# A change to a kernel

A Trainium2 kernel in raw Bass. Each change is traced through the code before it is run; then its result is given, and at the end why.

## The inputs

From the reference program:

~~~python
kernel_name = 'mk_flamingo_gated_d1_seqx_r2_308a24'
~~~

The reference program's inputs, by name, type and shape:

~~~text
x: float32 [4, 1024, 512]
ctx_768: float32 [4, 2048, 384]
g_xattn: float32 [1]
g_ffn: float32 [1]
L0_xattn_Wq: float32 [512, 512]
L0_xattn_bq: float32 [512]
L0_xattn_Wk: float32 [384, 512]
L0_xattn_bk: float32 [512]
L0_xattn_Wv: float32 [384, 512]
L0_xattn_bv: float32 [512]
L0_xattn_Wo: float32 [512, 512]
L0_xattn_bo: float32 [512]
L0_ffn_ln_gamma: float32 [512]
L0_ffn_ln_beta: float32 [512]
L0_ffn_fc1_q: int32 [512, 2048]
L0_ffn_fc1_scales: float32 [4, 2048]
L0_ffn_fc1_bias: float32 [2048]
L0_ffn_fc2_q: int32 [2048, 512]
L0_ffn_fc2_scales: float32 [16, 512]
L0_ffn_fc2_bias: float32 [512]
~~~

## The kernel

This version passes the check below. Parts that the changes do not touch are left out, as marked.

~~~python
import itertools
import math
from contextlib import ExitStack
import concourse.bass as bass
from concourse import mybir
ALU = mybir.AluOpType
ACT = mybir.ActivationFunctionType
AX_X = mybir.AxisListType.X
F32 = mybir.dt.float32
F32R = mybir.dt.float32r
I32 = mybir.dt.int32
P = 128
BANK = 512
HEADS = 16
D = 32
# ... lines 16 to 21 stand in the diff
    eng.wait_ge(sem, value)
def wait_alone(eng, sem, value, passed):
# ... lines 24 to 30 left out
def run_steps(eng, step, total, unroll, first=1, last=0, tail=0):
    bodies = total // unroll
    for base in range(first):
        for slot in range(unroll):
            step(base, slot)
    with eng.Fori(first, bodies - last) as base:
        for slot in range(unroll):
# ... lines 38 to 40 left out
class Core:
    def __init__(self, nc, ctx):
        self.nc, self.ctx = nc, ctx
        self.ps = ctx.enter_context(nc.psum_tensor("ps", [P, 8, BANK], F32))
    def sb(self, ctx, name, shape, dt=F32):
        return ctx.enter_context(self.nc.sbuf_tensor(name, shape, dt))
    def sem(self, ctx, name):
        return ctx.enter_context(self.nc.semaphore(name))
# ... lines 49 to 56 left out
def project_inputs(k, A, H, x, wq, bq, qT_d, ctx_in, wk, bk, wv, bv, kT_d, v_d):
    nc, ps = k.nc, k.ps
    B, SQ, C = x.shape
    SK, CK = ctx_in.shape[1:]
    KTQ, KTC, MT, TT = C // P, CK // P, C // P, BANK // P
# ... lines 62 to 74 left out
    for j, (is_x, _) in enumerate(items):
        stored_by.append((stored_by[j - 2] if j >= 2 else 0) + (32 if is_x else 48))
    where = {item: j for j, item in enumerate(items)}
    with ExitStack() as ctx:
        sb = lambda name, shape, dt=F32: k.sb(ctx, "pi_" + name, shape, dt)
        sem = lambda name: k.sem(ctx, "pi_" + name)
        out_hi, out_lo, v_out = [None, None], [None, None], [None, None]
# ... lines 82 to 87 left out
        sums = [sb(name, [P, BANK]) for name in ("q_sq_sum", "k_sq_sum")]
        names = ("k", "v", "q")
        kt_of = {"k": KTC, "v": KTC, "q": KTQ}
        w_hi = {n: sb(f"w{n}_hi", [P, kt_of[n], C], F32R) for n in names}
        w_lo = {n: sb(f"w{n}_lo", [P, kt_of[n], C], F32R) for n in names}
# ... lines 93 to 100 left out
        x_in = [sb(f"x_in{i}", [P, TT, C]) for i in range(2)]
# ... lines 102 to 115 left out
        bias_in = sem("bias_in")
# ... lines 117 to 135 left out
        stored = H["inputs_stored"]
# ... lines 137 to 141 left out
        def _(pool):
# ... lines 143 to 157 left out
        def _(sp):
# ... lines 159 to 167 left out
            def store(j):
                is_x, i = items[j]
                chunks = (SQ if is_x else SK) // BANK
                batch, chunk, par = i // chunks, i % chunks, j % 2
# ... lines 172 to 212 left out
        def _(pe):
# ... lines 214 to 231 left out
            def project(j):
# ... lines 233 to 237 left out
                for n in ("q",) if is_x else ("k", "v"):
# ... lines 239 to 241 left out
                    for m in range(MT):
                        need(pe, left, n_out - 3)
                        cols = slice(P * m, P * (m + 1))
# ... lines 245 to 263 left out
        def _(act):
# ... lines 265 to 299 left out
        def _(dve):
            def split_weight(n):
                dve.wait_ge(w_rounded, names.index(n) + 1)
                hi = w_hi[n][:, :, :].bitcast(F32)
# ... lines 304 to 397 left out
def attend(k, A, H, T, shape, qT_d, kT_d, v_d, oT_d, sum_d, inv_d, w1_codes, fc1_q, w1_loaded, x, wo, bo, g_attn, g_ffn):
    nc, ps = k.nc, k.ps
    B, SQ, SK = shape
    N_HEADS = B * HEADS
    HALVES = SQ // BANK
    QT = BANK // P
    PER_HEAD = HALVES * QT
    BUFS = 3
    UNROLL = BUFS * PER_HEAD
    BODY = UNROLL // QT
    STEPS = N_HEADS * PER_HEAD
    UNITS = N_HEADS * HALVES
# ... lines 410 to 424 left out
    with ExitStack() as ctx:
        sb = lambda name, shape, dt=F32: k.sb(ctx, "at_" + name, shape, dt)
        sem = lambda name: k.sem(ctx, "at_" + name)
        k_stack, q_stack, v_head = H["k_stack"], H["q_stack"], H["v_head"]
# ... lines 429 to 446 left out
        score_done = sem("score_done")
# ... lines 448 to 457 left out
        pv_done = sem("pv_done")
        partial_done = sem("partial_done")
# ... lines 460 to 466 stand in the diff
        wo_loaded = sem("wo_loaded")
        wo_split = sem("wo_split")
        bias_in = sem("bias_in")
        bias_done = sem("bias_done")
        out_loaded = [sem(f"out_loaded{i}") for i in range(2)]
        out_divided = sem("out_divided")
        out_hi = sem("out_hi")
        out_lo = sem("out_lo")
        block = ctx.enter_context(nc.Block())
        EARLY = N_HEADS - HEADS
# ... lines 477 to 488 stand in the diff
                steps(eng, True)
            with eng.Else():
                steps(eng, False)
        @block.gpsimd
        def _(pool):
            def step(base, lane):
# ... lines 495 to 500 left out
                pool.tensor_tensor(gp_sum[lane % 2][:, :, :], pairs[:, 0:2, :], pairs[:, 2:4, :], ALU.add) \
                    .then_inc(gp_added, 1)
                for i in range(1, GP_ADDS):
                    pool.wait_ge(exp_done, KVT * unit + 2 * i + 4)
                    pool.wait_ge(gp_added, GP_ADDS * unit + i)
# ... lines 506 to 518 stand in the diff
            def lay_out_maxima(head, slot, half):
                unit = HALVES * head + half
                sp.wait_ge(split_done, SPLITS * (unit + 1))
                rows = q_stack[slot][PARTS:PARTS + 2, BANK * half:BANK * (half + 1)].bitcast(F32) \
                    .rearrange("w (t g r) -> w t g r", t=QT, g=P // D)
                for g in range(P // D):
                    block = turned[half][D * g:D * g + 2 * QT, :]
                    sp.dma_start(rows[:, :, g, :], block).then_inc(row_loaded[half], 16)
            def step(base, slot):
                if (n := at(base, slot, 0, BUFS, N_HEADS)) is not None and not (isinstance(n, int) and n < BUFS):
# ... lines 529 to 532 left out
                    for g in range(3):
# ... lines 534 to 536 left out
                        sp.dma_start(k_stack[slot][rows, :].bitcast(F32), kT_d[g % 2][r, :]) \
                            .then_inc(qk_loaded[slot], 16)
                    need(sp, pv_done, HALVES * (n - BUFS + 1))
# ... lines 540 to 562 stand in the diff
                        for i in range(3):
                            sp.dma_start(sum_d[i][bass.ds(n, 1), cols], result[half][D * (i + 1):D * (i + 1) + 1, :]) \
                                .then_inc(stored[half], 16)
                if (n := at(base, slot, 1, BUFS, N_HEADS)) is not None:
                    lay_out_maxima(n, (slot - 1) % BUFS, 0)
                    if isinstance(n, int) and n == N_HEADS - 1:
                        sp.wait_ge(inverted, 5)
                        sp.dma_start(by_partition(inv_d), early[:, 0, :]).then_inc(inv_stored, 16)
                        sp.wait_ge(tile_done, HALVES * KVT * (N_HEADS - 2))
                        load_outputs(0)
            def by_partition(sums):
                return sums[0:EARLY, :].rearrange("h n -> (h n)").rearrange("(p n) -> p n", p=P)
            def load_early_sums():
                for half in range(HALVES):
                    sp.wait_ge(stored[half], 64 * EARLY)
                for i in range(3):
                    sp.dma_start(early[:, i, :], by_partition(sum_d[i])).then_inc(sums_in, 16)
            def load_outputs(half):
# ... lines 581 to 591 stand in the diff
                heads = inv_d[0:HEADS, BANK * half:BANK * (half + 1)].rearrange("(k g) n -> g k n", g=P // D)
# ... lines 593 to 600 stand in the diff
            sp.dma_start(w1_codes[:, :, :], fc1_q.rearrange("(k p) n -> p k n", p=P)).then_inc(w1_loaded, 16)
# ... lines 602 to 608 stand in the diff
                if s is None:
                    return
                buf = slot // PER_HEAD
                rows = slice(P * (slot % PER_HEAD), P * (slot % PER_HEAD + 1))
# ... lines 613 to 618 left out
                if n % 2:
                    mm.then_inc(score_done, 1)
            def keys(base, slot, i):
# ... lines 622 to 626 left out
                if kv == 0:
                    pe.wait_ge(row_loaded[lane % HALVES], 64 * (BUFS * base + (slot - KEYS) // PER_HEAD + 1))
# ... lines 629 to 635 left out
            def spread_maxima(base, slot):
# ... lines 637 to 641 left out
                for t in range(QT):
                    cols = slice(P * t, P * (t + 1))
# ... lines 644 to 724 left out
        def _(pe):
# ... lines 726 to 728 left out
        def act_steps(act, clipping):
# ... lines 730 to 758 left out
            def gather(base, slot):
# ... lines 760 to 762 left out
                act.wait_ge(fold_done, unit + 1)
# ... lines 764 to 773 left out
                exps(base, slot, 2)
                exps(base, slot, 3)
# ... lines 776 to 789 stand in the diff
                dve.wait_ge(score_done, 2 * s + half + 1)
                dst = half_max[:, slot, half:half + 1]
# ... lines 792 to 798 left out
            def split_maxima(base, slot):
                if slot % QT != QT - 1 or at(base, slot, 0, UNROLL, STEPS) is None:
                    return
                unit, first = BODY * base + slot // QT, slot - (QT - 1)
# ... lines 803 to 805 left out
                dve.wait_ge(max_done, 2 * QT * (unit + 1))
                need(dve, split_done, n)
                if clipping:
# ... lines 809 to 812 left out
                    dve.tensor_scalar(neg[:, 0:QT], row_max[:, :], -1.0, None, ALU.mult).then_inc(split_done, 1)
# ... lines 814 to 846 left out
            def invert_early(n):
# ... lines 848 to 851 left out
                elif n < 5:
                    dve.wait_ge(inverted, 2)
                    part = early[:, 0, P * (n - 2):P * (n - 1)]
# ... lines 855 to 870 left out
        def _(dve):
# ... lines 872 to 875 left out
            dve.tensor_scalar(T["ones_r"][:, :], A["ident"][:, :], 0.0, 1.0, ALU.mult, ALU.add).then_inc(bias_done, 1)
            dve.tensor_scalar(T["bias"][:, :].rearrange("p (a n) -> p a n", n=P), spread, 0.0, None, ALU.mult) \
                .then_inc(bias_done, 1)
            by_path(dve, dve_steps)
            dve.wait_ge(wo_split, 2)
# ... lines 881 to 886 stand in the diff
                    need(dve, out_lo, n - 1)
                    dve.tensor_tensor(tile, first_outputs(half, 0)[:, kt, :], first_outputs(half, 1)[:, kt, :], ALU.mult) \
                        .then_inc(out_divided, 1)
                    dve.wait_ge(out_divided, n + 1)
                    dve.tensor_copy(T["oT_hi"][half][:, kt, :], tile).then_inc(out_hi, 1)
                    dve.wait_ge(out_hi, n + 1)
                    dve.tensor_tensor(T["oT_lo"][half][:, kt, :], tile, T["oT_hi"][half][:, kt, :].bitcast(F32),
                                      ALU.subtract).then_inc(out_lo, 1)
def restore_weight(dve, temp, codes, scales, restored):
    dve.scalar_tensor_tensor(temp, codes, -ZERO_POINT, scales, ALU.add, ALU.mult).then_inc(restored, 1)
def second_norm_roots(act, A, small, tiles, end, root):
# ... lines 898 to 900 left out
    act.activation(A["root2"][:, tiles], small[:, 4, :], ACT.Sqrt, bias=A["eps"][:, 0:1]).then_inc(root, 1)
def second_norm_coefs(dve, A, small, tiles, end, root):
    dve.tensor_copy(small[:, 0, :], A["mv_all"][:, tiles, 1]).then_inc(end, 1)
    dve.tensor_copy(A["mean1"][:, tiles], A["mv_all"][:, tiles, 0]).then_inc(end, 1)
# ... lines 905 to 910 left out
    dve.wait_ge(root, 2)
    dve.reciprocal(small[:, 5, :], A["root2"][:, tiles]).then_inc(end, 1)
# ... lines 913 to 919 stand in the diff
    CH = B * SQ // BANK
    STORED = CH - 2
    PER = SQ // BANK
    x_rows = x.rearrange("b (t p) c -> (b t) p c", p=P)
    gamma, beta, b1, b2 = ff_in
    F = w1.shape[2]
    SCALES = KT * F // P
    TURNED = [("s1_t", SCALES), ("gam", KT), ("bet", KT), ("b1_t", F // P)]
    AHEAD = 2
    with ExitStack() as ctx:
        sb = lambda name, shape, dt=F32: k.sb(ctx, "po_" + name, shape, dt)
        sem = lambda name: k.sem(ctx, "po_" + name)
        w_hi, w_lo, oT_hi, oT_lo = (T[name] for name in ("w_hi", "w_lo", "oT_hi", "oT_lo"))
        sums = sb("sums", [P, 3, HEADS * SQ // P])
        oT_in = [T["oT_in0"], T["oT_in1"]]
        inverse = [T["inverse0"], T["inverse1"]]
        x_in = [x_keep[0], x_keep[1], sb("x_in", [P, TT, C])]
        rows = sb("rows", [sum(n for _, n in TURNED), P])
        stats = sb("stats", [P, TT, 6])
        small = sb("small", [P, 6, TT * (CH - 1)])
        c_in = sem("c_in")
# ... lines 941 to 947 stand in the diff
        ohi_done = sem("ohi_done")
        olo_done = sem("olo_done")
        tanh_done = sem("tanh_done")
        gate_done = sem("gate_done")
        out_done = sem("out_done")
# ... lines 953 to 961 left out
        root = sem("root")
        block = ctx.enter_context(nc.Block())
# ... lines 964 to 970 stand in the diff
                        .then_inc(div_done, 1)
# ... lines 972 to 978 stand in the diff
                             .rearrange("(k p) n -> p k n", p=P)).then_inc(o_loaded[par], 16)
                if s == CH - PER:
                    sp.wait_ge(inverted, 3)
                    sp.dma_start(by_partition(inv_d), sums[:, 0, :]).then_inc(inv_stored, 16)
                if batch == B - 1:
                    sp.wait_ge(inv_stored, 16)
                heads = inv_d[HEADS * batch:HEADS * (batch + 1), cols].rearrange("(k g) n -> g k n", g=P // D)
                for g in range(P // D):
                    sp.dma_start(inverse[par][D * g:D * (g + 1), :, :], heads[g].partition_broadcast(D)) \
                        .then_inc(o_loaded[par], 16)
            def load_x(c):
# ... lines 990 to 992 left out
                    sp.wait_ge(stat_done, TT * (c - 2))
                sp.dma_start(x_in[i][:, :, :], x_rows[TT * c:TT * (c + 1)].rearrange("t p c -> p t c")) \
# ... lines 995 to 1002 stand in the diff
                                            *(v.rearrange("(m p) -> m p", p=P) for v in (gamma, beta, b1)))):
                sp.dma_start(rows[start:start + n, :], src).then_inc(scales_in, 16)
# ... lines 1005 to 1010 stand in the diff
                if 0 <= s - 1 < STORED:
                    sp.wait_ge(x1_done, TT * s)
                    sp.dma_start(x1_d[TT * (s - 1):TT * s].rearrange("t p c -> p t c"), x_in[(s - 1) % 3][:, :, :]) \
# ... lines 1014 to 1019 stand in the diff
        def _(pe):
            for c in range(1, CH):
                par = c % 2
                need(pe, ohi_done, KT * (c + 1 - AHEAD))
                need(pe, olo_done, KT * (c + 1 - AHEAD))
                for t in range(TT):
# ... lines 1026 to 1031 left out
                    pe.matmul(ps[:, 4 * par + t, :], T["ones_r"][:, :], T["bias"][:, :], start=False, stop=True) \
                        .then_inc(out_done, 1)
# ... lines 1034 to 1040 left out
        def _(act):
            act.wait_ge(T["gates_in"], 32)
            act.activation(A["tanhs"][:, :], T["gates"][:, :], ACT.Tanh).then_inc(tanh_done, 1)
            for s in range(AHEAD, CH):
                par = s % 2
# ... lines 1046 to 1052 stand in the diff
                    for name, n in TURNED:
                        act.copy(A[name][:, :], ps[:, 4, start:start + n]).then_inc(scales_done, 1)
                        start += n
            second_norm_roots(act, A, small, slice(0, TT * (CH - 1)), end, root)
        @block.vector
        def _(dve):
# ... lines 1059 to 1061 left out
            for s in range(1, CH + 1):
                par, c = s % 2, s - 1
                if AHEAD <= s < CH:
                    need(dve, out_done, TT * (s - 2))
# ... lines 1066 to 1072 stand in the diff
                    second_norm_coefs(dve, A, small, slice(0, TT * (CH - 1)), end, root)
                i = c % 3
                dve.wait_ge(x_loaded[i], 16 * (c // 3 + 1))
                for t in range(TT):
                    need(dve, out_done, TT * (c - 1) + t + 1)
                    dve.scalar_tensor_tensor(x_in[i][:, t, :], ps[:, 4 * (c % 2) + t, :], A["tanhs"][:, 0:1],
                                             x_in[i][:, t, :], ALU.mult, ALU.add).then_inc(x1_done, 1)
                if c == 0:
                    dve.wait_ge(w1_loaded, 16)
                cols = slice(F // CH * c, F // CH * (c + 1))
# ... lines 1083 to 1085 left out
                for t in range(TT):
                    dve.wait_ge(x1_done, TT * c + t + 1)
                    dve.bn_stats(stats[:, t, :], x_in[i][:, t, :]).then_inc(stat_done, 1)
# ... lines 1089 to 1091 left out
                if s == 2:
                    dve.wait_ge(sums_in, 48)
                    dve.tensor_tensor(sums[:, 0, :], sums[:, 0, :], sums[:, 1, :], ALU.add).then_inc(inverted, 1)
                    dve.wait_ge(inverted, 1)
                    dve.tensor_tensor(sums[:, 0, :], sums[:, 0, :], sums[:, 2, :], ALU.add).then_inc(inverted, 1)
                    dve.wait_ge(inverted, 2)
                    dve.reciprocal(sums[:, 0, :], sums[:, 0, :]).then_inc(inverted, 1)
                if s == 2:
                    dve.wait_ge(gate_done, 2)
# ... lines 1101 to 1107 stand in the diff
    F = w1.shape[2]
    FT = F // P
    CH = R // TT
# ... lines 1111 to 1118 stand in the diff
        sem = lambda name: k.sem(ctx, "ff_" + name)
        gam, bet, b1_t, b2_half, s1_t = A["gam"], A["bet"], A["b1_t"], A["b2_half"], A["s1_t"]
# ... lines 1121 to 1124 left out
        normed = sb("normed", [P, TT, C])
        h = [sb(f"h{i}", [P, BANK]) for i in range(2)]
        h_hi = [sb(f"h_hi{i}", [P, KT, BANK], F32R) for i in range(2)]
        h_lo = [sb(f"h_lo{i}", [P, KT, BANK], F32R) for i in range(2)]
# ... lines 1129 to 1135 stand in the diff
        passed = sem("passed")
        end = sem("end")
# ... lines 1138 to 1141 left out
        kept_done = sem("kept_done")
        base_done = sem("base_done")
# ... lines 1144 to 1154 left out
        out_done = sem("out_done")
# ... lines 1156 to 1168 left out
        def _(sp):
            def step(base, slot):
                c = 2 * base + slot
                sp.wait_ge(out_done, TT * c + TT)
                sp.dma_start(out_rows[bass.ds(row_tile(c), TT)].rearrange("t p c -> p t c"), x_in[slot][:, :, :]) \
                    .then_inc(out_stored[slot], 16)
                if not isinstance(c, int) or c + 2 < CH:
# ... lines 1176 to 1187 stand in the diff
        def turn(pe, c, kt, bank):
            pe.wait_ge(normed_done, TT * c + TT)
# ... lines 1190 to 1193 left out
        def _(pe):
            def step(base, slot):
                if (s := at(base, slot, 0, UNROLL, STEPS)) is not None:
                    f = slot % FT
                    if f == 0:
                        c = 2 * base + slot // FT
                        pe.wait_ge(hhi_done, KT * c + KT)
                        pe.wait_ge(hlo_done, KT * c + KT)
                    hi, lo = h_hi[slot // FT], h_lo[slot // FT]
                    c = next_chunk(base, slot)
                    for kt in range(KT):
                        if kt == 0:
                            need(pe, acc_done, s)
                            if TURN < f <= TURN + KT and c is not None:
                                pe.wait_ge(h_done, KT * c + f - TURN)
# ... lines 1209 to 1217 left out
                if (e := at(base, slot, LAG, UNROLL, STEPS)) is not None:
                    f = (slot - LAG) % FT
                    chunk = 2 * base + (slot - LAG) // FT
# ... lines 1221 to 1223 left out
                    for t in range(TT):
                        if f == 0:
                            need(pe, out_done, TT * (chunk - 1) + t + 1)
                        cols = slice(P * t, P * (t + 1))
# ... lines 1228 to 1244 left out
        def _(act):
            def step(base, slot):
                if (s := at(base, slot, 0, UNROLL, STEPS)) is not None:
                    f = slot % FT
                    act.wait_ge(first_done, KT * s + 1)
# ... lines 1250 to 1264 left out
                    act.activation(y_hi[f % 2][:, :], y[f % 2][:, :], ACT.Identity).then_inc(yhi_done, 1)
# ... lines 1266 to 1269 left out
            run_steps(act, step, STEPS, UNROLL, first=1, last=1)
        @block.gpsimd
# ... lines 1272 to 1280 stand in the diff
            def coefs(par, loads, c):
                need(dve, x_loaded[par], 16 * loads)
                need(dve, normed_done, TT * c)
                need(dve, kept_done, TT * c)
                for i, src in enumerate(("mean1", "norm12", "keep2")):
                    dve.tensor_copy(coef[:, i, :], A[src][:, bass.ds(row_tile(c), TT)]).then_inc(coef_done, 1)
            def norm(par, c, t):
# ... lines 1288 to 1290 left out
                dve.tensor_scalar(normed[:, t, :], x_in[par][:, t, :], coef[:, 0, t:t + 1], coef[:, 1, t:t + 1],
                                  ALU.subtract, ALU.mult).then_inc(normed_done, 1)
            def keep(par, c, t):
                dve.wait_ge(normed_done, TT * c + t + 1)
                dve.scalar_tensor_tensor(x_in[par][:, t, :], normed[:, t, :], coef[:, 2, t:t + 1],
                                         x_in[par][:, t, :], ALU.mult, ALU.add).then_inc(kept_done, 1)
            def restore(f):
                if f % GROUP == 0:
                    dve.wait_ge(w2_loaded[f // GROUP], 32)
# ... lines 1300 to 1305 left out
            def split_y(base, slot):
                if (s := at(base, slot, 1, UNROLL, STEPS)) is not None:
# ... lines 1308 to 1310 left out
                    dve.tensor_tensor(y_lo[f % 2][:, :], y[f % 2][:, :], y_hi[f % 2][:, :].bitcast(F32),
                                      ALU.subtract).then_inc(ylo_done, 1)
            def sum_first(s, f):
                for kt in range(1, KT):
                    dve.wait_ge(first_done, KT * s + kt + 1)
# ... lines 1316 to 1319 left out
                    dve.scalar_tensor_tensor(acc[f % 2][:, :], ps[:, 4 + kt, :], s1_t[:, FT * kt + f:FT * kt + f + 1],
                                             acc[f % 2][:, :], ALU.mult, ALU.add).then_inc(sum_done, 1)
            def split_h(par, c, kt):
                need(dve, first_done, FT * KT * (c - 1))
                dve.wait_ge(h_done, KT * c + kt + 1)
                dve.tensor_copy(h_hi[par][:, kt, :], h[kt % 2][:, :]).then_inc(hhi_done, 1)
                dve.wait_ge(hhi_done, KT * c + kt + 1)
                dve.tensor_tensor(h_lo[par][:, kt, :], h[kt % 2][:, :], h_hi[par][:, kt, :].bitcast(F32),
                                  ALU.subtract).then_inc(hlo_done, 1)
            def step(base, slot):
                split_y(base, slot)
                if (s := at(base, slot, 0, UNROLL, STEPS)) is not None:
                    f = slot % FT
                    pieces = pieces_at(f) if isinstance(s, int) and s < FT else []
                    for piece in pieces:
                        restore(piece)
# ... lines 1336 to 1341 stand in the diff
                    if c is not None:
                        par, loads = (slot // FT + 1) % 2, base + (slot // FT)
                        if f == COEFS:
                            coefs(par, loads, c)
                        if NORM <= f < NORM + TT:
                            norm(par, c, f - NORM)
                            keep(par, c, f - NORM)
                        if TURN <= f < TURN + KT:
                            split_h(par, c, f - TURN)
                if (slot - LAG) % FT == FT - 1 and at(base, slot, LAG, UNROLL, STEPS) is not None:
# ... lines 1352 to 1358 stand in the diff
            coefs(0, 0, 0)
            for t in range(TT):
# ... lines 1361 to 1376 stand in the diff
    SK = ctx_768.shape[1]
    F = fc1_q.shape[1]
    ROWS = B * SQ // P
    def dram(name, shape):
        return nc.dram_tensor(name, shape, F32, kind="Internal").ap()
# ... lines 1382 to 1384 left out
    oT_d = dram("oT", (B * C, SQ))
    sum_d = [dram(f"sums{i}", (B * HEADS, SQ)) for i in range(3)]
    inv_d = dram("inverse_sums", (B * HEADS, SQ))
    x1_d = dram("x1", (ROWS, P, C))
    with ExitStack() as ctx:
        k = Core(nc, ctx)
        A = {name: k.sb(ctx, name, shape, dt) for name, shape, dt in (
            ("ident", [P, P], F32), ("fold", [P, D], F32), ("clip_path", [1, 1], I32), ("clip_high", [P, 1], F32),
            ("clip_low", [P, 1], F32))}
        KEPT = (
            ("mean1", [P, ROWS]), ("root2", [P, ROWS]), ("norm12", [P, ROWS]), ("keep2", [P, ROWS]),
            ("half_gate", [P, 1]), ("tanhs", [P, 2]), ("eps", [P, 1]), ("mv_all", [P, ROWS, 2]),
            ("gam", [P, C // P]), ("bet", [P, C // P]), ("b1_t", [P, F // P]), ("s1_t", [P, C // P * F // P]),
            ("b2_half", [P, C]))
        SPARE = 3 * (SQ + SK + SK // P * D) - 2 * BANK // P * C - sum(math.prod(shape[1:]) for _, shape in KEPT)
        with ExitStack() as heads:
            H = {"q_stack": [k.sb(heads, f"q_stack{i}", [P, SQ], F32R) for i in range(3)],
                 "k_stack": [k.sb(heads, f"k_stack{i}", [P, SK], F32R) for i in range(3)],
                 "v_head": [k.sb(heads, f"v_head{i}", [P, SK // P, D]) for i in range(3)]}
        H |= {name: [k.sem(ctx, f"{name}{i}") for i in range(n)] for name, n in (
            ("qk_loaded", 3), ("v_loaded", 3), ("inputs_stored", 2))}
        H["ones_done"] = k.sem(ctx, "ones_done")
        H["reserved"] = C // P * F
        A |= {name: k.sb(ctx, name, shape) for name, shape in KEPT}
        x_keep = [k.sb(ctx, f"x_keep{i}", [P, BANK // P, C]) for i in range(2)]
        spare = k.sb(ctx, "spare", [P, SPARE])
        project_inputs(k, A, H, x, wq, bq, qT_d, ctx_768, wk, bk, wv, bv, kT_d, v_d)
        with ExitStack() as first:
            w1_codes = k.sb(first, "w1_codes", [P, C // P, F], I32)
# ... lines 1414 to 1424 stand in the diff
                T["probT0"] = k.sb(first, "probT0", [P, SK // P, BANK])
            T["oT_in1"], T["inverse1"] = (k.sb(bridge, f"{name}1", tiles) for name in ("oT_in", "inverse"))
            hi1, lo1 = (k.sb(bridge, f"oT_{part}1", tiles, F32R) for part in ("hi", "lo"))
            with ExitStack() as first:
                T["early"] = k.sb(first, "early", [P, 3, (B - 1) * HEADS * SQ // P])
                T["wo_raw"] = k.sb(first, "wo_raw", tiles)
                T["bias_lo"] = k.sb(first, "bias_lo", [P, C])
            lo0, hi0 = (k.sb(bridge, f"oT_{part}0", tiles, F32R) for part in ("lo", "hi"))
            T["oT_hi"], T["oT_lo"] = [hi0, hi1], [lo0, lo1]
            T["w_hi"], T["w_lo"] = (k.sb(bridge, f"wo_{part}", [P, C // P, C], F32R) for part in ("hi", "lo"))
            T["gates"] = k.sb(bridge, "gates", [P, 2])
            T["ones_r"] = k.sb(bridge, "ones_r", [P, P], F32R)
            T["bias"] = k.sb(bridge, "bias", [P, C], F32R)
# ... lines 1438 to 1446 stand in the diff
        'L0_ffn_fc2_bias']
_OUTS = [((4, 1024, 512), 'float32')]
# ... lines 1449 to 1459 left out
    for i, (shape, dtype) in enumerate(_OUTS):
# ... lines 1461 to 1466 left out
~~~

## The check

Each version is built for the chip and then run in the instruction-level simulator with its race detector on. The run must end, and the outputs must be finite and agree with the reference within bounds. A version can fail by a data race, a semaphore race, a deadlock, NaN or inf, wrong values, a read of memory that it has not written, or a refusal by the build. The simulator fills memory that was never written with NaN and refuses most reads of bytes that still belong to an earlier tile. The race detector takes semaphore waits and drains, with what follows from them, as order. Queue order serves between TensorE's matmuls and transposes, except in the row-tile case below; on another engine it does not order a compute instruction's write after an earlier compute instruction's read, whatever the distance. It also counts as data races, when nothing orders them, two engines on one PSUM bank and 32-partition quadrant, reads included; two matmuls from different row tiles of one tiling mode into one bank and quadrant; and two Pool instructions in which different Q7 cores both read or both write the same 16 partitions, the cores being counted from each operand's start partition. A wait on an engine's compute instruction covers its earlier compute instructions. Most reads of SBUF or PSUM bytes last written under another tensor's name are refused, padding included.

## Change 1, to the kernel above

~~~diff
--- before.py
+++ after.py
@@ -16,6 +16,8 @@
 CLAMP = 10000.0
 EPS = 1e-5
 ZERO_POINT = 128.0
+GROUP = 4
+W2_EARLY = 2
 def need(eng, sem, value):
     if isinstance(value, int) and value <= 0:
         return
@@ -460,7 +462,7 @@
         partial_read = sem("partial_read")
         fold_done = sem("fold_done")
         gather_done = sem("gather_done")
-        stored = [sem(f"stored{i}") for i in range(2)]
+        stored = T["stored"]
         sums_in = sem("sums_in")
         inverted = sem("inverted")
         inv_stored = sem("inv_stored")
@@ -477,12 +479,11 @@
         INVERT, PROJECT = STEPS - 2 * QT, STEPS + 4
         early = T["early"]
         x_rows = x.rearrange("b (t p) c -> (b t) p c", p=P)
-        out_in = [(H["k_stack"][1], H["k_stack"][2]), (T["oT_in1"], T["inverse1"])]
         bias, bias_lo = T["bias"][0:2, :], T["bias_lo"][0:2, :]
         def first_outputs(half, which):
             if half == 0:
-                return out_in[0][which][:, :].bitcast(F32).rearrange("p (k n) -> p k n", n=BANK)
-            return out_in[1][which][:, :, :]
+                return H["k_stack"][1 + which][:, :].bitcast(F32).rearrange("p (k n) -> p k n", n=BANK)
+            return T[("oT_in0", "inverse0")[which]]
         def by_path(eng, steps):
             clipping = eng.value_load(A["clip_path"][0:1, 0:1], min_val=0, max_val=1)
             with eng.If(clipping > 0):
@@ -506,13 +507,13 @@
                     pool.tensor_tensor(gp_sum[lane % 2][:, :, :], gp_sum[lane % 2][:, :, :],
                                        pairs[:, 2 * i + 2:2 * i + 4, :], ALU.add).then_inc(gp_added, 1)
             pool.memset(ones[:, :], 1.0).then_inc(const, 1)
-            pool.wait_ge(wo_split, 1)
-            pool.tensor_tensor(T["w_lo"][:, :, :], T["wo_raw"][:, :, :], T["w_hi"][:, :, :].bitcast(F32),
-                               ALU.subtract).then_inc(wo_split, 1)
             pool.wait_ge(bias_done, 3)
             pool.tensor_tensor(bias_lo, bias_lo, bias.bitcast(F32), ALU.subtract).then_inc(bias_done, 1)
             pool.wait_ge(bias_done, 6)
             pool.tensor_tensor(bias, bias.bitcast(F32), bias_lo, ALU.add).then_inc(bias_done, 1)
+            pool.wait_ge(wo_split, 1)
+            pool.tensor_tensor(T["w_lo"][:, :, :], T["wo_raw"][:, :, :], T["w_hi"][:, :, :].bitcast(F32),
+                               ALU.subtract).then_inc(wo_split, 1)
             run_steps(pool, step, UNITS, BODY, first=1)
         @block.sync
         def _(sp):
@@ -540,23 +541,24 @@
                     sp.dma_start(v_head[slot][:, :, :].rearrange("p t d -> p (t d)"),
                                  v_d[bass.ds(n, 1)].rearrange("h p n -> (h p) n")).then_inc(v_loaded[slot], 16)
                 if (n := at(base, slot, 2, BUFS, N_HEADS)) is not None:
-                    lay_out_maxima(n, (slot - 2) % BUFS, 1)
                     if isinstance(n, int) and n == N_HEADS - 1:
                         sp.wait_ge(tile_done, HALVES * KVT * (N_HEADS - 1))
                         load_inverse(0)
+                    lay_out_maxima(n, (slot - 2) % BUFS, 1)
                 if (n := at(base, slot, BUFS, BUFS, N_HEADS)) is not None:
                     last = isinstance(n, int) and n == N_HEADS - 1
                     for half in range(HALVES):
-                        if last and half == 1:
-                            sp.wait_ge(fold_done, UNITS - 1)
+                        if last and half == 0:
+                            sp.wait_ge(out_divided, QT)
                             load_outputs(1)
                             load_inverse(1)
+                            sp.wait_ge(fold_done, UNITS - 1)
+                            load_third()
+                        if last and half == 1:
                             sp.wait_ge(tile_done, HALVES * KVT * N_HEADS)
                             for c in range(2):
                                 sp.dma_start(T["x_keep"][c][:, :, :], x_rows[QT * c:QT * (c + 1)].rearrange("t p c -> p t c")) \
                                     .then_inc(T["x_loaded"][c], 16)
-                            sp.wait_ge(out_lo, QT)
-                            load_third()
                         sp.wait_ge(gather_done, HALVES * n + half + 1)
                         cols = slice(BANK * half, BANK * (half + 1))
                         sp.dma_start(oT_d[bass.ds(D * n, D), cols], result[half][0:D, :]).then_inc(stored[half], 16)
@@ -581,11 +583,11 @@
                 sp.dma_start(first_outputs(half, 0), oT_d[0:HEADS * D, BANK * half:BANK * (half + 1)]
                              .rearrange("(k p) n -> p k n", p=P)).then_inc(out_loaded[half], 16)
             def load_third():
-                sp.dma_start(T["oT_in0"][:, :, :], oT_d[HEADS * D:2 * HEADS * D, 0:BANK].rearrange("(k p) n -> p k n", p=P)) \
+                sp.dma_start(T["oT_in1"][:, :, :], oT_d[HEADS * D:2 * HEADS * D, 0:BANK].rearrange("(k p) n -> p k n", p=P)) \
                     .then_inc(T["o_loaded"], 16)
                 heads = inv_d[HEADS:2 * HEADS, 0:BANK].rearrange("(k g) n -> g k n", g=P // D)
                 for g in range(P // D):
-                    sp.dma_start(T["inverse0"][D * g:D * (g + 1), :, :], heads[g].partition_broadcast(D)) \
+                    sp.dma_start(T["inverse1"][D * g:D * (g + 1), :, :], heads[g].partition_broadcast(D)) \
                         .then_inc(T["o_loaded"], 16)
             def load_inverse(half):
                 sp.wait_ge(inv_stored, 16)
@@ -593,8 +595,9 @@
                 for g in range(P // D):
                     sp.dma_start(first_outputs(half, 1)[D * g:D * (g + 1), :, :], heads[g].partition_broadcast(D)) \
                         .then_inc(out_loaded[half], 16)
+            sp.wait_ge(score_done, 1)
+            sp.dma_start(bias_lo, bo.partition_broadcast(2)).then_inc(bias_in, 16)
             sp.dma_start(T["wo_raw"][:, :, :], wo.rearrange("(k p) n -> p k n", p=P)).then_inc(wo_loaded, 16)
-            sp.dma_start(bias_lo, bo.partition_broadcast(2)).then_inc(bias_in, 16)
             for i, g in enumerate((g_attn, g_ffn)):
                 sp.dma_start(T["gates"][:, i:i + 1], g.partition_broadcast(P)).then_inc(T["gates_in"], 16)
             sp.wait_ge(H["inputs_stored"][1], H["last_stored"])
@@ -602,7 +605,6 @@
             run_steps(sp, step, N_HEADS, BUFS, first=2, tail=BUFS)
             for half in range(HALVES):
                 sp.wait_ge(row_loaded[half], 64 * N_HEADS)
-                sp.wait_ge(stored[half], 64 * N_HEADS)
         def pe_steps(pe, clipping):
             def scores(base, slot, n):
                 s = at(base, slot, 0, UNROLL, STEPS)
@@ -776,14 +778,14 @@
             run_steps(act, step, STEPS, UNROLL, first=1, tail=TAIL)
         @block.scalar
         def _(act):
-            act.wait_ge(wo_loaded, 16)
-            act.activation(T["w_hi"][:, :, :], T["wo_raw"][:, :, :], ACT.Identity).then_inc(wo_split, 1)
             act.wait_ge(bias_in, 16)
             act.wait_ge(bias_done, 2)
             act.activation(bias, bias_lo, ACT.Identity).then_inc(bias_done, 1)
             act.wait_ge(bias_done, 4)
             act.activation(bias, bias.bitcast(F32), ACT.Identity, scale=A["ident"][0:2, 0:1]).then_inc(bias_done, 1)
             act.activation(bias_lo, bias_lo, ACT.Identity, scale=A["ident"][0:2, 1:2]).then_inc(bias_done, 1)
+            act.wait_ge(wo_loaded, 16)
+            act.activation(T["w_hi"][:, :, :], T["wo_raw"][:, :, :], ACT.Identity).then_inc(wo_split, 1)
             by_path(act, act_steps)
         def dve_steps(dve, clipping):
             def maxima(slot, s, half):
@@ -881,6 +883,8 @@
             dve.wait_ge(max_done, 2 * STEPS)
             for half in range(HALVES):
                 dve.wait_ge(out_loaded[half], 80)
+                if half:
+                    dve.wait_ge(fold_done, UNITS - 1)
                 for kt in range(QT):
                     n = QT * half + kt
                     tile = clipped[:, BANK * (kt % 2):BANK * (kt % 2 + 1)]
@@ -913,7 +917,15 @@
     dve.tensor_scalar(A["keep2"][:, tiles], A["root2"][:, tiles], A["tanhs"][:, 1:2], None, ALU.mult).then_inc(end, 1)
     dve.wait_ge(end, 6)
     dve.tensor_tensor(A["norm12"][:, tiles], small[:, 2, :], small[:, 5, :], ALU.mult).then_inc(end, 1)
-def project_out(k, A, T, x, oT_d, sum_d, inv_d, x1_d, x_keep, w1_codes, w1, w1_loaded, ff_in, fc1_scales):
+def load_w2(sp, w2_raw, fc2_q, fc2_scales, w2_loaded, i, which=(1, 0)):
+    q = slice(GROUP * i, GROUP * (i + 1))
+    for part in which:
+        if part:
+            sp.dma_start(w2_raw[1][:, q, :], fc2_q.rearrange("(k p) n -> p k n", p=P)[:, q, :]).then_inc(w2_loaded[i], 16)
+        else:
+            sp.dma_start(w2_raw[0][:, BANK * q.start:BANK * q.stop], fc2_scales[q, :]
+                         .rearrange("k n -> (k n)").partition_broadcast(P)).then_inc(w2_loaded[i], 16)
+def project_out(k, A, T, x, oT_d, sum_d, inv_d, x1_d, x_keep, w1_codes, w1, w1_loaded, ff_in, fc1_scales, w2_in):
     nc, ps = k.nc, k.ps
     B, SQ, C = x.shape
     KT, TT = C // P, BANK // P
@@ -941,7 +953,7 @@
         sums_in = sem("sums_in")
         inverted = sem("inverted")
         inv_stored = sem("inv_stored")
-        o_loaded = [T["o_loaded"], sem("o_loaded1")]
+        o_loaded = [sem("o_loaded0"), T["o_loaded"]]
         x_loaded = T["x_loaded"] + [sem("x_loaded2")]
         x1_stored = [sem(f"x1_stored{i}") for i in range(3)]
         div_done = sem("div_done")
@@ -964,7 +976,7 @@
         @block.gpsimd
         def _(pool):
             for s in range(AHEAD, CH):
-                par = s % 2
+                par = (s + 1) % 2
                 pool.wait_ge(o_loaded[par], 80 * (s // 2))
                 for kt in range(KT):
                     pool.tensor_tensor(oT_in[par][:, kt, :], oT_in[par][:, kt, :], inverse[par][:, kt, :], ALU.mult) \
@@ -972,7 +984,7 @@
         @block.sync
         def _(sp):
             def load_outputs(s):
-                batch, half, par = s // PER, s % PER, s % 2
+                batch, half, par = s // PER, s % PER, (s + 1) % 2
                 cols = slice(BANK * half, BANK * (half + 1))
                 need(sp, olo_done, KT * (s - 1 - AHEAD))
                 sp.dma_start(oT_in[par][:, :, :], oT_d[C * batch:C * (batch + 1), cols]
@@ -995,8 +1007,6 @@
                     .then_inc(x_loaded[i], 16)
             def by_partition(heads):
                 return heads[HEADS * (B - 1):HEADS * B, :].rearrange("h n -> (h n)").rearrange("(p n) -> p n", p=P)
-            for i in range(3):
-                sp.dma_start(sums[:, i, :], by_partition(sum_d[i])).then_inc(sums_in, 16)
             load_outputs(3)
             start = 0
             for (_, n), src in zip(TURNED, (fc1_scales.rearrange("k (f p) -> (k f) p", p=P),
@@ -1005,6 +1015,10 @@
                 start += n
             sp.dma_start(A["b2_half"][:, :], b2.partition_broadcast(P)).then_inc(c_in, 16)
             load_x(2)
+            for stored in T["stored"]:
+                sp.wait_ge(stored, 64 * B * HEADS)
+            for i in range(3):
+                sp.dma_start(sums[:, i, :], by_partition(sum_d[i])).then_inc(sums_in, 16)
             for s in range(1, CH):
                 if AHEAD + 2 <= s + 2 < CH:
                     load_outputs(s + 2)
@@ -1014,6 +1028,12 @@
                         .then_inc(x1_stored[(s - 1) % 3], 16)
                 if 3 <= s + 1 < CH:
                     load_x(s + 1)
+            sp.wait_ge(olo_done, KT * (CH - 1 - AHEAD))
+            for i in range(W2_EARLY):
+                load_w2(sp, *w2_in, T["w2_loaded"], i, (0,))
+            sp.wait_ge(out_done, TT * (CH - 2))
+            for i in range(W2_EARLY):
+                load_w2(sp, *w2_in, T["w2_loaded"], i, (1,))
             for i in range(3):
                 sp.wait_ge(x1_stored[i], 16 * (STORED // 3))
         @block.tensor
@@ -1046,7 +1066,7 @@
                 need(act, out_done, TT * (s - 2))
                 for kt in range(KT):
                     act.wait_ge(div_done, KT * (s - AHEAD) + kt + 1)
-                    act.activation(oT_hi[par][:, kt, :], oT_in[par][:, kt, :], ACT.Identity).then_inc(ohi_done, 1)
+                    act.activation(oT_hi[par][:, kt, :], oT_in[1 - par][:, kt, :], ACT.Identity).then_inc(ohi_done, 1)
                 if s == 3:
                     act.wait_ge(scales_turned, 1)
                     start = 0
@@ -1066,7 +1086,7 @@
                     for kt in range(KT):
                         n = KT * (s - AHEAD) + kt
                         dve.wait_ge(ohi_done, n + 1)
-                        dve.tensor_tensor(oT_lo[par][:, kt, :], oT_in[par][:, kt, :], oT_hi[par][:, kt, :].bitcast(F32),
+                        dve.tensor_tensor(oT_lo[par][:, kt, :], oT_in[1 - par][:, kt, :], oT_hi[par][:, kt, :].bitcast(F32),
                                           ALU.subtract).then_inc(olo_done, 1)
                 if s == CH:
                     dve.wait_ge(mv_done, TT * (CH - 1))
@@ -1101,7 +1121,7 @@
                     dve.wait_ge(c_in, 16)
                     dve.tensor_scalar(A["b2_half"][:, :], A["b2_half"][:, :], A["half_gate"][:, 0:1], None, ALU.mult) \
                         .then_inc(gate_done, 1)
-def feed_forward(k, A, x1_d, x_in, w1, w2_raw, w2, fc2_q, fc2_scales, out):
+def feed_forward(k, A, x1_d, x_in, w1, w2_raw, w2, w2_loaded, fc2_q, fc2_scales, out):
     nc, ps = k.nc, k.ps
     R, _, C = x1_d.shape
     KT, TT = C // P, BANK // P
@@ -1111,8 +1131,7 @@
     UNROLL = 2 * FT
     STEPS = CH * FT
     LAG = 2
-    GROUP = 4
-    W2_AHEAD = 3
+    W2_AHEAD = 1
     out_rows = out.rearrange("b (t p) c -> (b t) p c", p=P)
     with ExitStack() as ctx:
         sb = lambda name, shape, dt=F32: k.sb(ctx, "ff_" + name, shape, dt)
@@ -1129,7 +1148,6 @@
         y = [sb(f"y{i}", [P, BANK]) for i in range(2)]
         y_hi = [sb(f"y_hi{i}", [P, BANK], F32R) for i in range(2)]
         y_lo = [sb(f"y_lo{i}", [P, BANK], F32R) for i in range(2)]
-        w2_loaded = [sem(f"w2_loaded{i}") for i in range(FT // GROUP)]
         restored = sem("restored")
         whi_done = sem("whi_done")
         wlo_done = sem("wlo_done")
@@ -1176,12 +1194,8 @@
                     sp.wait_ge(out_stored[slot], 16 * base + 16)
                     sp.dma_start(x_in[slot][:, :, :], x1_d[bass.ds(TT * c, TT)].rearrange("t p c -> p t c")) \
                         .then_inc(x_loaded[slot], 16)
-            for i in range(FT // GROUP):
-                q = slice(GROUP * i, GROUP * (i + 1))
-                sp.dma_start(w2_raw[1][:, q, :], fc2_q.rearrange("(k p) n -> p k n", p=P)[:, q, :]) \
-                    .then_inc(w2_loaded[i], 16)
-                sp.dma_start(w2_raw[0][:, BANK * q.start:BANK * q.stop], fc2_scales[q, :]
-                             .rearrange("k n -> (k n)").partition_broadcast(P)).then_inc(w2_loaded[i], 16)
+            for i in range(W2_EARLY, FT // GROUP):
+                load_w2(sp, w2_raw, fc2_q, fc2_scales, w2_loaded, i)
             run_steps(sp, step, CH, 2, first=1, last=1)
             for i in range(2):
                 sp.wait_ge(out_stored[i], 16 * (CH // 2))
@@ -1272,9 +1286,10 @@
         def _(pool):
             def step(base, slot):
                 c = 2 * base + slot
-                pool.wait_ge(kept_done, TT * c + TT)
-                pool.tensor_tensor(x_in[slot][:, :, :], x_in[slot][:, :, :],
-                                   b2_half[:, :].unsqueeze(1).to_broadcast([P, TT, C]), ALU.add).then_inc(base_done, 1)
+                for t in range(TT):
+                    pool.wait_ge(kept_done, TT * c + t + 1)
+                    pool.tensor_tensor(x_in[slot][:, t, :], x_in[slot][:, t, :], b2_half[:, :], ALU.add) \
+                        .then_inc(base_done, 1)
             run_steps(pool, step, CH, 2, first=1)
         @block.vector
         def _(dve):
@@ -1336,6 +1351,8 @@
                     sum_first(s, f)
                     for piece in pieces:
                         split_weight(piece)
+                    if isinstance(s, int) and s < TT:
+                        keep(0, 0, s)
                     if isinstance(s, int) and s == SECOND:
                         second_norm_coefs(dve, A, small, last_tiles, end, root)
                     c = next_chunk(base, slot)
@@ -1352,7 +1369,7 @@
                     chunk = 2 * base + (slot - LAG) // FT
                     par = (slot - LAG) // FT % 2
                     dve.wait_ge(second_done, FT * chunk + FT)
-                    dve.wait_ge(base_done, chunk + 1)
+                    dve.wait_ge(base_done, TT * chunk + TT)
                     for t in range(TT):
                         dve.scalar_tensor_tensor(x_in[par][:, t, :], ps[:, t, :], A["half_gate"][:, 0:1],
                                                  x_in[par][:, t, :], ALU.mult, ALU.add).then_inc(out_done, 1)
@@ -1361,16 +1378,10 @@
                 norm(0, 0, t)
             for kt in range(KT):
                 split_h(0, 0, kt)
-            for t in range(TT):
-                keep(0, 0, t)
             for piece in pieces_at(-1):
                 restore(piece)
                 split_weight(piece)
             run_steps(dve, step, STEPS, UNROLL, first=1, last=1, tail=LAG)
-def weight_space(k, ctx, name, tiles, cols):
-    with ExitStack() as first:
-        raw = [k.sb(first, f"{name}_scales", [P, tiles * cols]), k.sb(first, f"{name}_codes", [P, tiles, cols], I32)]
-    return raw, [k.sb(ctx, f"{name}_{part}", [P, tiles, cols], F32R) for part in ("hi", "lo")]
 def gated_cross_attention_block(nc, x, ctx_768, g_xattn, g_ffn, wq, bq, wk, bk, wv, bv, wo, bo,
                                 ln_gamma, ln_beta, fc1_q, fc1_scales, fc1_bias, fc2_q, fc2_scales, fc2_bias, out):
     B, SQ, C = x.shape
@@ -1414,11 +1425,15 @@
         w1 = k.sb(ctx, "w1", [P, C // P, F], F32R)
         w1_loaded = k.sem(ctx, "w1_loaded")
         T = {"first_done": k.sem(ctx, "first_done"), "gates_in": k.sem(ctx, "gates_in"), "x_keep": x_keep,
+             "stored": [k.sem(ctx, f"stored{i}") for i in range(2)],
+             "w2_loaded": [k.sem(ctx, f"w2_loaded{i}") for i in range(F // BANK)],
              "x_loaded": [k.sem(ctx, f"x_loaded{i}") for i in range(2)], "o_loaded": k.sem(ctx, "o_loaded")}
         for i, name in enumerate(("oT_in0", "inverse0")):
             start = 3 * SQ + (1 + i) * SK + SPARE - 3 * (SQ + SK + SK // P * D)
             assert 0 <= start and start + SK <= SPARE
             T[name] = spare[:, start:start + SK].rearrange("p (k n) -> p k n", n=BANK)
+        with ExitStack() as first:
+            w2_raw = [k.sb(first, "w2_scales", [P, F // P * C]), k.sb(first, "w2_codes", [P, F // P, C], I32)]
         with ExitStack() as bridge:
             tiles = [P, C // P, BANK]
             with ExitStack() as first:
@@ -1438,9 +1453,9 @@
             attend(k, A, H, T, (B, SQ, SK), qT_d, kT_d, v_d, oT_d, sum_d, inv_d, w1_codes, fc1_q, w1_loaded, x, wo, bo,
                    g_xattn, g_ffn)
             project_out(k, A, T, x, oT_d, sum_d, inv_d, x1_d, x_keep, w1_codes, w1, w1_loaded,
-                        (ln_gamma, ln_beta, fc1_bias, fc2_bias), fc1_scales)
-        w2_raw, w2 = weight_space(k, ctx, "w2", F // P, C)
-        feed_forward(k, A, x1_d, x_keep, w1, w2_raw, w2, fc2_q, fc2_scales, out)
+                        (ln_gamma, ln_beta, fc1_bias, fc2_bias), fc1_scales, (w2_raw, fc2_q, fc2_scales))
+        w2 = [k.sb(ctx, f"w2_{part}", [P, F // P, C], F32R) for part in ("hi", "lo")]
+        feed_forward(k, A, x1_d, x_keep, w1, w2_raw, w2, T["w2_loaded"], fc2_q, fc2_scales, out)
 _INS = ['x', 'ctx_768', 'g_xattn', 'g_ffn', 'L0_xattn_Wq', 'L0_xattn_bq', 'L0_xattn_Wk', 'L0_xattn_bk',
         'L0_xattn_Wv', 'L0_xattn_bv', 'L0_xattn_Wo', 'L0_xattn_bo', 'L0_ffn_ln_gamma', 'L0_ffn_ln_beta',
         'L0_ffn_fc1_q', 'L0_ffn_fc1_scales', 'L0_ffn_fc1_bias', 'L0_ffn_fc2_q', 'L0_ffn_fc2_scales',
~~~

### Trace

1. Hunks in order.
- `GROUP`, `W2_EARLY = 2` become global.
- `stored` moves to the outer `T["stored"]`.
- `first_outputs(1, ·)` now names `oT_in0`/`inverse0` (views of `spare`).
- Pool and ACT run the bias work before the `wo` split.
- SP tail: `load_inverse(0)` earlier. `load_outputs(1)`/`load_inverse(1)` go behind `out_divided >= QT`, and `load_third` behind `fold_done >= UNITS - 1`. The `out_lo` wait goes.
- `load_third` writes `oT_in1`/`inverse1`.
- SP start waits `score_done >= 1`, and `bias_lo` loads first.
- The end-of-attend `stored` wait goes.
- DVE gains a `fold_done` wait for half 1.
- `load_w2` is new.
- `project_out`: the parity of `oT_in`, `inverse` and `o_loaded` flips. The `sums` loads move behind `stored`. Two w2 groups load early.
- `feed_forward`: `W2_AHEAD` goes 3 to 1, `w2_loaded` comes from outside, the pool add is per tile, and `keep(0,0,·)` moves into the steps.
- `w2_raw` is allocated before `bridge` and freed at once, so it aliases the bridge tensors.

2. Numbers. B=4, SQ=1024, C=512, QT=KT=TT=4, HALVES=2, N_HEADS=64, UNITS=128, CH=8. `first_outputs(0,·)` views a `[P, SK]` tensor as k=4 by 512, so SK=2048. `w2_loaded` had `FT // GROUP` entries and now has `F // BANK` = F/512, which is the same count.

3. Where are `oT_in0`/`inverse0`? `start = 3*SQ + (1+i)*SK + SPARE - total`. The freed `heads` region has 3·1024 + 3·2048 + 3·512 = 10752 words, and `spare` ends it. So the two views sit at words 5120 and 7168 of the region, exactly `k_stack[1]` and `k_stack[2]`. They share bytes with the half-0 buffers.

4. Can `load_outputs(1)` overwrite half-0 data that is still being read? The DVE reads `first_outputs(0,·)` only in the multiply that increments `out_divided`; the fourth one gives 4 = QT. `sp.wait_ge(out_divided, QT)` covers all four. The later hi/lo steps read `tile`, not these bytes. The DVE reads half 1 under the `spare` name, which the DMA wrote, after `out_loaded[1] >= 80` (16 + 4·16). The hazard is closed.

5. Can that earlier wait deadlock? It now stands before the store of head 63, half 0. `out_divided >= 4` needs `out_loaded[0]` = 80, from loads SP has already issued (`load_outputs(0)` at n=63 of the lag-1 branch, `load_inverse(0)` at lag 2). It also needs `wo_split >= 2` and the end of `dve_steps`. The DVE steps could depend on `stored`. In the old order SP stored unit 126 before waiting on `out_lo`. Now units up to 125 are stored before the wait. With two `result` buffers, the gathers of 126 and 127 need only the stores of 124 and 125. The gather lines 760–773 are left out, and the printed lines show no cycle.

6. `load_inverse(0)` moved above `lay_out_maxima(63, ·, 1)`. Its wait is `tile_done >= HALVES*KVT*63`, which means heads 0–62 only. Head 62's row layouts were issued in earlier steps, so the wait does not need the layout that follows it. Head 63 uses slot 0, and `k_stack[2]` belonged to head 62, which this wait covers.

7. `load_third` writes `oT_in1`/`inverse1`. These are allocated after the freed `probT0` `[P,16,512]` (8192 words), so they alias its first 4096 words. The old code wrote the same buffers behind the same `fold_done >= UNITS - 1`, and that count means units 0–126 are folded. The sources are `oT_d` rows 512–1023 and `inv_d[16:32]`. `inv_stored` is waited in `load_inverse`, and the early `stored` waits cover heads below 48. It is closed by the retained `fold_done` wait.

8. Removed order for the DVE. Half 1 writes `oT_hi[1]`/`oT_lo[1]`, which alias `probT0` words 4096–8191. Formerly `out_loaded[1]` implied `fold_done >= 127`. The new `dve.wait_ge(fold_done, UNITS - 1)` restores exactly that order.

9. `score_done >= 1` at SP start. Scores of head 0 need the stacks. The step skips loads for `n < BUFS`, so those loads come from the earlier phase and not from this SP stream. Whether PE waits on `bias_done` or `wo_split` before its first score is in lines 726–728, which are left out. `bias_done` counts: DVE 1, 2; ACT 3; pool 4; ACT 5, 6; pool 7. `wo_split`: ACT 1, pool 2. Both chains keep their internal order after the swap.

10. `stored` removed at the end of attend. The final stores read `result` in SBUF and write `oT_d` rows of head 63 and `sum_d`. The DRAM readers come after the new wait `stored >= 64*64`: the `sums` loads, and `load_outputs(6)`, `load_outputs(7)` in the loop. `load_outputs(3)` reads batch 1 only. On the SBUF side, `po_` tensors reuse the `at_` bytes. Among the early writers are the `rows` and `x_in[2]` DMAs, issued before that wait. `x_in[2]` starts 384 words into the scope and spans 2048 words. Whether `result` lies there depends on lines 429–446, which are left out. This is an open risk.

11. Parity. s=2 gives par=1, `o_loaded[1] = T["o_loaded"]`, wait 80, met by `load_third` into `oT_in1`. s=3 gives par=0, `o_loaded0` wait 80. s=4 gives par 1 at 160, and s=7 gives par 0 at 240. ACT and DVE use `par = s % 2` and read `oT_in[1 - par]`, which is the same buffer. `load_outputs(4)` needs `olo_done >= 4`, which frees s=2's buffer. The pool's read of `inverse` is covered through `div_done`, `ohi_done` and `olo_done`.

12. Early w2 loads. With F=2048, `w2_scales` is 8192 words at bridge offset 0, and `w2_codes` follows. Groups 0–1 of the scales write words 0–4095, which are `oT_in1` and `inverse1`, last used at s=6. `olo_done >= 4*(8-1-2)` = 20 covers s=2..6. The codes write words 8192–12287. The layout is `hi1` 4096, `lo1` 6144, `lo0` 8192, `hi0` 10240, so these words are `lo0`/`hi0`. PE last reads them at c=6. `out_done` counts from c=1, so c=6 ends at 24 = `TT*(CH-2)`, which matches the wait. s=7 uses `spare`, `hi1` and `lo1`, which are untouched.

13. Space. `w2_raw` is 64 KiB at the base where `weight_space` put it before. It is freed, so `w2` hi/lo overlay it as before. The total does not grow.

14. `w2_loaded[i]` reaches 32 with both parts, and `restore` waits for 32. The `W2_AHEAD` use in `pieces_at` is left out.

15. `keep(0,0,s)` for s=0..3 lies in base 0, where s is an int. `kept_done` still counts 1–4 in tile order. `coefs` for chunk 1 needs `kept_done >= 4`, which holds if COEFS ≥ 3 (the value is not printed). The pool tiles write disjoint columns on the same partitions. `base_done` reaches 4c+4, which matches the new wait.

16. Weighing. No printed line gives a certain fault. The possible faults, in order: an SBUF race between the last `result` stores and early `po_` writes (step 10), then a deadlock from the start wait or the tail wait (steps 9 and 5). The riskiest new access is the early w2 load over live bridge bytes, closed by `olo_done >= 20` and `out_done >= 24`. The forecast is a pass.

Verdict before the run: it passes the check (chance of passing: 66 in 100).

### Result

The version failed with a data race.

~~~text
RaceCondition: Single-core race (core 0)
WRITE(spare) without proper synchronization with prior op READ(v_head0) which is PE instruction #8837, but this WRITE is only synchronized with PE instructions through #8832. The current op is SDMA packets on HWDGE queue of SP (qSPDynamicHW) engines 0,1,2,3,4,5,6,7,8,9,10,11,12,13,14,15 (#1573 on engine 0).
Prior Instruction I-8482 :  PE Matmult wait:S[at_gather_done]>=126 out=[dt.float32@ps_set+3584:[[4096, 32], [1, 512]]] in=[dt.float32@probT0_set:[[8192, 128], [1, 512]], dt.float32@v_head0_set:[[512, 128], [1, 32]]] start_tensor_calc=True stop_tensor_calc=False tile_size=(128, 32) tile_position=(0, 0) 
Current Instruction I-4962 :  SP DMACopy wait:S[at_inv_stored]>=16 out=[dt.float32@spare_set+2276:[[5860, 32], [512, 4], [1, 512]]] in=[dt.float32@inverse_sums_set+512:[[0, 32], [4096, 4], [1, 512]]] queue=qSPDynamicHW mode=Copy oob_is_err=True cce_op=AluOpType.bypass single_packet=False ant_dge_precooked=True  update:S[at_out_loaded1]+=16
~~~

## Trying a fix

The SP copy writes `spare` words 2276 to 4323, which is `inverse0`, from `inverse_sums` offset 512: it is `load_inverse(1)`. The PE matmul opens a PV group that waits `gather_done` >= 126, likely unit 127; it reads `v_head0`, slot 63 % 3. Unpadded, `KEPT` is 796 words and `inverse0` ends exactly where `v_head0` begins. Tensors of 1, 2 and 4 words likely occupy padded slots; with 32-byte slots they add 28 words, pushing the view's end into `v_head0`. Change 1 moved this load behind `out_divided` >= 4 only, before PE finishes head 63. The repair must order it after the last PV read: `pv_done` >= `UNITS`, since `pv_done` counts units. Waiting there, after unit 126 is stored, needs no guessed padding; `load_outputs(1)` reaches only `k_stack` bytes.

~~~diff
--- before.py
+++ after.py
@@ -552,5 +552,4 @@
                             sp.wait_ge(out_divided, QT)
                             load_outputs(1)
-                            load_inverse(1)
                             sp.wait_ge(fold_done, UNITS - 1)
                             load_third()
@@ -560,4 +559,6 @@
                                 sp.dma_start(T["x_keep"][c][:, :, :], x_rows[QT * c:QT * (c + 1)].rearrange("t p c -> p t c")) \
                                     .then_inc(T["x_loaded"][c], 16)
+                            sp.wait_ge(pv_done, UNITS)
+                            load_inverse(1)
                         sp.wait_ge(gather_done, HALVES * n + half + 1)
                         cols = slice(BANK * half, BANK * (half + 1))
~~~

`pv_done` >= 128 puts every PV read of `v_head0` before the write, whatever the padding. The last PV needs `gather_done` >= 126, and SP has stored unit 126 by then, so no cycle shows. `out_loaded[1]` still totals 80. The moved load stays the only writer of those bytes. What remains is a fault this one hid: early `po_` writes over `result` after the dropped `stored` wait, or the early w2 loads. A pass is somewhat more likely than not. Chance of passing: 66 in 100.

The patched version passed the check.

The run, not repeated on a chip, confirms the missing order; the patch cures the race but gives up the early `load_inverse(1)`. The padding stays inferred and the overlap remains; rounding the sizes in `SPARE` is another place to mend. "likely unit 127", a guess at left-out lines, fits badly: trace step 7 ties `probT0` to unit 126. So "The last PV needs `gather_done` >= 126" is likely off by one too: the group of unit 127 would wait for 127, a count that SP's store of unit 126 already waits for. That `pv_done` counts units is read from SP's printed wait `HALVES * (n - BUFS + 1)`; its increments are in left-out lines. "stays the only writer of those bytes" is false: `project_out` later loads `inverse[0]`.

## Why change 1 failed

In the passing kernel `load_third` wrote `inverse0` later, behind `sp.wait_ge(tile_done, HALVES * KVT * N_HEADS)` and `sp.wait_ge(out_lo, QT)`; which wait covered the last PV reads depends on left-out lines. With the same layout a chip would be harmed whenever the DMA lands first, since the matmul would take inverse sums as values (not run).

The trace in hindsight. Step 3 went wrong: "`spare` ends it. So the two views sit at words 5120 and 7168 of the region, exactly `k_stack[1]` and `k_stack[2]`." It assumed that the `KEPT` tensors pack without gaps.

The rounding rule is not printed, but `v_head0` directly follows `k_stack[2]`, so any rounding of the small tensors pushes `inverse0` into it. Step 6 had already placed head 63 in slot 0. With 8-word rounding the views start at 5148 and 7196.

Step 4's "The hazard is closed" therefore covered only the DVE readers. Step 16 named another access, the early w2 load, as the riskiest.

The code that steps 9 and 10 doubted stands unchanged in the patched version. Step 5's early wait on `out_divided` stands too. The run reported a fault in none of them.

To carry over. When a change moves a write into a hand-placed alias view earlier, recompute the view's offset from the allocation sizes, allowing for rounding of small tensors. Then check that the new wait covers the last accesses to every tensor whose bytes the view touches, one just past its intended end included.
